# Recommendation tower: embedding lookups, pairwise field dot products, three-layer MLP

A Trainium2 kernel in raw Bass, and a series of changes to it. Each change is traced through the code, then its result is given.

The kernel handles 2048 rows as 16 tiles of 128. Seventeen small fields are looked up by one-hot matmuls into PSUM, and the vector engine picks the right candidate by a maximum; fifteen large fields are gathered by GpSimd DMAs straight into `emb`. The vector engine multiplies the field vectors pairwise into `prod`, the tensor engine turns the products and sums them (the last sums are made on the vector engine), and three matmul layers follow, with activations on the scalar engine (in the last tile partly on the vector engine). The sync engine loads most tables, the small fields' ids, dense features and weights; the scalar engine loads the other tables and the gather ids. Each engine runs its own program, and counting semaphores such as `landed`, `made`, `summed`, `picked` and `looked` order every exchange of a buffer or PSUM bank.

## The inputs

The reference program's inputs, by name, type and shape:

~~~text
dense_ctx: float32 [2048, 16]
ids: int32 [2048, 32]
tbl_0: float32 [12500, 16]
tbl_1: float32 [1000, 16]
tbl_2: float32 [1250, 16]
tbl_3: float32 [1000, 16]
tbl_4: float32 [1000, 16]
tbl_5: float32 [12500, 16]
tbl_6: float32 [1250, 16]
tbl_7: float32 [125000, 16]
tbl_8: float32 [125000, 16]
tbl_9: float32 [12500, 16]
tbl_10: float32 [12500, 16]
tbl_11: float32 [1000, 16]
tbl_12: float32 [1250, 16]
tbl_13: float32 [125000, 16]
tbl_14: float32 [1250, 16]
tbl_15: float32 [125000, 16]
tbl_16: float32 [1250, 16]
tbl_17: float32 [125000, 16]
tbl_18: float32 [1000, 16]
tbl_19: float32 [1250, 16]
tbl_20: float32 [1250, 16]
tbl_21: float32 [1250, 16]
tbl_22: float32 [1250, 16]
tbl_23: float32 [1000, 16]
tbl_24: float32 [1000, 16]
tbl_25: float32 [1250, 16]
tbl_26: float32 [12500, 16]
tbl_27: float32 [125000, 16]
tbl_28: float32 [12500, 16]
tbl_29: float32 [125000, 16]
tbl_30: float32 [125000, 16]
tbl_31: float32 [125000, 16]
W_top1: float32 [512, 512]
b_top1: float32 [512]
W_top2: float32 [512, 256]
b_top2: float32 [256]
W_top3: float32 [256, 1]
~~~

## The kernel

This version passes the check below. Parts that the changes do not touch are left out, as marked.

~~~python
from contextlib import ExitStack
import concourse.bass as bass
from concourse import mybir
P = 128
B, F, D = 2048, 32, 16
N_DENSE, H1, H2 = 16, 512, 256
N_PAIRS = F * (F - 1) // 2
TILES = B // P
CHUNKS = (N_PAIRS + N_DENSE) // P
LAST = N_PAIRS - (CHUNKS - 1) * P
F32 = mybir.dt.float32
BF16 = mybir.dt.bfloat16
F16 = mybir.dt.float16
I32 = mybir.dt.int32
ALU = mybir.AluOpType
ACT = mybir.ActivationFunctionType
AX = mybir.AxisListType
VOCABS = [12500, 1000, 1250, 1000, 1000, 12500, 1250, 125000, 125000, 12500, 12500, 1000, 1250, 125000, 1250, 125000,
          1250, 125000, 1000, 1250, 1250, 1250, 1250, 1000, 1000, 1250, 12500, 125000, 12500, 125000, 125000, 125000]
SMALL = [f for f in range(F) if VOCABS[f] == 1250] + [f for f in range(F) if VOCABS[f] == 1000]
LARGE = [f for f in range(F) if f not in SMALL]
FIELDS = SMALL + LARGE
S = len(SMALL)
TENS = sum(VOCABS[f] == 1250 for f in SMALL)
EIGHTS = S - TENS
ROWS = 125
CANDS = [VOCABS[f] // ROWS for f in SMALL]
CAND_AT = [sum(CANDS[:i]) for i in range(S + 1)]
N_CANDS = CAND_AT[S]
SLOTS = max(CANDS)
FAR = -2.0 ** 126
ROUNDS = [(0, 3), (3, 3), (6, 2), (8, 2), (10, 4), (14, 3)]
PARTS = 3
SUB = 16
EVEN = ROWS // 16 * 16
STRETCHES = [(0, 9), (9, 8)]
TURNED = 4
GROUPS = [7, 5, 3]
GROUP_AT = [S + sum(GROUPS[:g]) for g in range(len(GROUPS) + 1)]
SHIFTS = (S - 1) // 2
CIRCLES = [(GROUPS[0] - 1) // 2, (GROUPS[1] - 1) // 2, 0]
SMALL_PLACE = SHIFTS
PLACES = [SHIFTS + GROUP_AT[g] + sum(CIRCLES[:g + 1]) for g in range(len(GROUPS))]
N_PLACES = SHIFTS + F + sum(CIRCLES)
PAIR_AT = [0, S * SHIFTS]
for g_, n_ in enumerate(GROUPS):
    PAIR_AT.append(PAIR_AT[-1] + n_ * GROUP_AT[g_])
    PAIR_AT.append(PAIR_AT[-1] + n_ * (n_ - 1) // 2)
TURN_SUMS = 3
SUM_AT = TURN_SUMS * P
N_SUMS = N_PAIRS - SUM_AT
LAST_PIECES = [(1, 0, 3), (1, 3, 2), (2, 0, 1), (2, 1, 1), (2, 2, 1)]
def mlp_input_rows():
    rows = []
    def pair(i, j):
        a, b = sorted((FIELDS[i], FIELDS[j]))
        rows.append(a * (2 * F - a - 1) // 2 + b - a - 1)
# ... lines 58 to 73 left out
    return rows + list(range(N_PAIRS, N_PAIRS + N_DENSE))
def runs_of(fields):
    runs = []
    for pos, f in enumerate(fields):
        if runs and runs[-1][1] + runs[-1][2] == f:
            runs[-1][2] += 1
        else:
            runs.append([pos, f, 1])
    return runs
def dlrm_tower(nc, dense, ids, small_ids, ids_dram, tables, w1, b1, w2, b2, w3, out):
    with ExitStack() as ctx:
        def sb(name, shape, dt=F32):
            return ctx.enter_context(nc.sbuf_tensor(name, shape, dt))
        def sem(name):
            return ctx.enter_context(nc.semaphore(name))
# ... lines 89 to 99 left out
        row = sb("row", [P, 1])
        minus_row = sb("minus_row", [P, 1])
        row_ten_int = sb("row_ten_int", [P, 1], I32)
        row_ten = sb("row_ten", [P, 1])
        one = sb("one", [P, 1])
        scrap = sb("scrap", [P, 1])
        cand_int = sb("cand_int", [P, SLOTS], I32)
        field_int = sb("field_int", [P, TENS, SLOTS], I32)
        place_int = sb("place_int", [P, TENS * SLOTS], I32)
        same_field = sb("same_field", [P, TENS * SLOTS])
        same_place = sb("same_place", [P, TENS * SLOTS])
        others = sb("others", [P, TENS * SLOTS], BF16)
        far_ten = sb("far_ten", [P, TENS * D * SLOTS], BF16)
        far_eight = sb("far_eight", [P, EIGHTS * D * CANDS[TENS]], BF16)
        tenth = sb("tenth", [P, TILES, F], I32)
# ... lines 115 to 132 left out
        bank = ctx.enter_context(nc.psum_tensor("bank", [P, 8, 512], F32))
        Z_BANK, E_BANK, H1_BANK, H2_BANK, LOOK_BANK = 0, 2, 3, 5, 6
        Y_COL = 2 * P
        END_H1_BANK, END_H2_BANK = (3, 4, 6, 7), (5, 0)
        CAND_BANK, CAND_COL = 3, 400
        WAKE_BANK, WAKES = 5, 12
        TURN_BANK = [(6, 7), (3, 4), (5, 3), (4, 5)]
        first_ids_loaded = sem("first_ids_loaded")
        ids_loaded = sem("ids_loaded")
        flat_loaded = sem("flat_loaded")
        w_loaded = sem("w_loaded")
        dense_loaded = [sem(f"dense_loaded{i}") for i in range(2)]
        ident_zeroed = sem("ident_zeroed")
        ident_ready = sem("ident_ready")
        ident_bf_ready = sem("ident_bf_ready")
        iotas_made = sem("iotas_made")
        ones_made = sem("ones_made")
        consts_made = sem("consts_made")
        row_steps = sem("row_steps")
        others_steps = sem("others_steps")
# ... lines 153 to 165 left out
        first_onehot = sem("first_onehot")
        distance_made = sem("distance_made")
        onehot_made = sem("onehot_made")
        looked = sem("looked")
        picked = sem("picked")
        wrapped = sem("wrapped")
        landed = [[sem(f"landed{g}_{i}") for i in range(2)] for g in range(len(GROUPS))]
        last_landed = [sem(f"last_landed{i}") for i in range(len(LAST_PIECES))]
        e_copied = sem("e_copied")
        made = sem("made")
        last_made = sem("last_made")
        summed = sem("summed")
        z_summed = sem("z_summed")
        z_copied = sem("z_copied")
# ... lines 180 to 190 left out
        def cols_of(r):
            first, n = ROUNDS[r]
            return slice(CAND_AT[first] * D, CAND_AT[first + n] * D)
        def width_of(r):
            first, n = ROUNDS[r]
            return (CAND_AT[first + n] - CAND_AT[first]) * D
        def emb_at(t, place, n):
            return emb[:, bass.ds(t, 1), place * D:(place + n) * D]
        def strided(a, dims):
            return bass.AP(tensor=a.tensor, offset=a.offset, ap=[a.ap[0]] + dims)
        SMALL_STEP, GROUP0_STEP, CIRCLE0_STEP, GROUP1_STEP, CIRCLE1_STEP, BANK_STEP, LAST_STEP = range(7)
        GROUP_STEPS = [GROUP0_STEP, GROUP1_STEP, BANK_STEP]
        STEPS = 7
        COPIES = 3
        LAST_TILE = TILES - 1
        def steps_done(t, step):
            return STEPS * t + step + 1
        def copies_done(t, copy):
            return COPIES * t + copy + 1
        def chunks_done(t, c):
            return CHUNKS * t + c + 1
        SUMS = 2
        def sums_done(t, k):
            return SUMS * t + k + 1
        def rounds_done(t, r):
            return len(ROUNDS) * t + r + 1
        def stretches_done(t, k):
            return len(STRETCHES) * (t - 1) + k + 1
        block = ctx.enter_context(nc.Block())
        def load_tables(eng, r, skip=0, count=None):
            first, n = ROUNDS[r]
            for i in range(first + skip, first + (count or n)):
                rows = tables[SMALL[i]].rearrange("(p x) d -> p (x d)", x=CANDS[i])
                at = slice(CAND_AT[i] * D, CAND_AT[i + 1] * D)
                eng.dma_start(tab[0:EVEN, at], rows[0:EVEN, :]).then_inc(tab_loaded[r], 16)
                eng.dma_start(tab[EVEN:ROWS, at], rows[EVEN:ROWS, :]).then_inc(tab_loaded[r], 16)
        @block.sync
        def _(sp):
            sp.dma_start(ids_flat[:], small_ids.rearrange("f (p n) -> p f n", n=SUB)).then_inc(flat_loaded, 16)
            load_tables(sp, 0)
            def load_gids(t):
                sp.dma_start(gids[:, t % 2, :], scratch[t * S * P:(t + 1) * S * P].rearrange("(o x) -> o x", o=1)
                             .to_broadcast([P, S * P])).then_inc(gids_loaded[t % 2], 16)
            def load_dense(t):
                sp.dma_start(z_last[:, t % 2, N_SUMS:N_SUMS + N_DENSE], dense_v[:, t, :]
                             ).then_inc(dense_loaded[t % 2], 16)
            sp.wait_ge(groups_steps, 4)
            sp.dma_start(scratch.rearrange("(p x) -> p x", p=P), groups_f16[:].rearrange("p f n -> p (f n)")
                         ).then_inc(groups_stored, 16)
            load_tables(sp, 2)
            load_tables(sp, 4, 0, 2)
            sp.wait_ge(groups_stored, 16)
            load_gids(0)
            load_tables(sp, 4, 2)
            load_tables(sp, 5)
            load_gids(1)
            load_dense(0)
            load_dense(1)
            sp.dma_start(w1_sb[:], w1.rearrange("(c p) n -> p c n", p=P)).then_inc(w_loaded, 16)
            sp.dma_start(w2_sb[:], w2.rearrange("(c p) n -> p c n", p=P)).then_inc(w_loaded, 16)
            sp.dma_start(w3_sb[:], w3).then_inc(w_loaded, 16)
            sp.dma_start(b1_sb[:], b1).then_inc(w_loaded, 16)
            sp.dma_start(b2_sb[:], b2).then_inc(w_loaded, 16)
            sp.wait_ge(first_onehot, 1)
            load_gids(2)
            for t in range(2, TILES):
                if t + 1 < TILES:
                    sp.wait_ge(distance_made, stretches_done(t - 1, len(STRETCHES) - 1))
                    load_gids(t + 1)
                sp.wait_ge(summed, chunks_done(t - 2, CHUNKS - 1))
                load_dense(t)
            out_row = out.rearrange("b o -> o b")
            sp.wait_ge(y_copied, TILES)
            sp.dma_start(out_row[:, 0:LAST_TILE * P], y[:, 0:LAST_TILE * P]).then_inc(stored, 16)
            sp.wait_ge(y_copied, TILES + 1)
            sp.dma_start(out_row[:, LAST_TILE * P:B], y[:, LAST_TILE * P:B]).then_inc(stored, 16)
            sp.wait_ge(stored, 32)
        @block.gpsimd
        def _(pool):
            nc.gpsimd.iota(row_int[:], pattern=[[1, 1]], base=0, channel_multiplier=1).then_inc(iotas_made, 1)
            nc.gpsimd.iota(cand_int[:], pattern=[[1, SLOTS]], base=0, channel_multiplier=0).then_inc(iotas_made, 1)
            nc.gpsimd.iota(field_int[:], pattern=[[1, TENS], [0, SLOTS]], base=0, channel_multiplier=0
                           ).then_inc(iotas_made, 1)
            nc.gpsimd.iota(place_int[:], pattern=[[1, TENS * SLOTS]], base=0, channel_multiplier=0
                           ).then_inc(iotas_made, 1)
            nc.gpsimd.memset(ident[:], 0.0).then_inc(ident_zeroed, 1)
            pool.wait_ge(ident_zeroed, 1)
            nc.gpsimd.affine_select(out=ident[:], in_=ident[:], compare_op=ALU.not_equal, fill=1.0, base=0,
                                    pattern=[[-1, P]], channel_multiplier=1).then_inc(ident_ready, 1)
            pool.wait_ge(first_ids_loaded, 16)
            for t in range(TILES):
                if t == 1:
                    pool.wait_ge(ids_loaded, 16)
                for g, n in enumerate(GROUPS):
                    if t >= 2:
                        pool.wait_ge(made, steps_done(t - 2, GROUP_STEPS[g]))
                    for i in range(n):
                        f = FIELDS[GROUP_AT[g] + i]
                        at = (PLACES[g] + i) * D
                        done = landed[g][t % 2]
                        if t == LAST_TILE:
                            for k, (group, first, count) in enumerate(LAST_PIECES):
                                if group == g and first <= i < first + count:
                                    done = last_landed[k]
                        nc.gpsimd.indirect_dma_start(
                            emb[:, t, at:at + D], None, tables[f],
                            bass.IndirectOffsetOnAxis(ap=idx[:, t, f:f + 1], axis=0)
                        ).then_inc(done, 16)
        @block.vector
        def _(dve):
            nc.vector.memset(one[:], 1.0).then_inc(ones_made, 1)
            nc.vector.memset(y[:, 0:1], 0.0).then_inc(y_copied, 1)
            nc.vector.memset(y[:, 1:2], 0.0).then_inc(h1_done, 2)
            dve.wait_ge(iotas_made, 4)
            nc.vector.tensor_copy(row[:], row_int[:]).then_inc(row_steps, 1)
            nc.vector.tensor_scalar(minus_row[:], row_int[:], -1.0, None, ALU.mult).then_inc(consts_made, 1)
            nc.vector.tensor_copy(bank[:, CAND_BANK, CAND_COL:CAND_COL + SLOTS], cand_int[:]).then_inc(consts_made, 1)
            nc.vector.tensor_scalar(row_ten_int[:], row_int[:], 6554, None, ALU.mult).then_inc(row_steps, 1)
            dve.wait_ge(row_steps, 2)
            nc.vector.tensor_scalar(row_ten_int[:], row_ten_int[:], 16, None, ALU.logical_shift_right
                                    ).then_inc(row_steps, 1)
            dve.wait_ge(row_steps, 3)
            nc.vector.tensor_copy(row_ten[:], row_ten_int[:]).then_inc(row_steps, 1)
# ... lines 314 to 321 left out
            for far, fields, n in ((far_ten, TENS, SLOTS), (far_eight, EIGHTS, CANDS[TENS])):
                nc.vector.tensor_copy(far[:].rearrange("p (f d c) -> p f d c", d=D, c=n),
                                      strided(others[:], [[SLOTS, fields], [0, D], [1, n]])).then_inc(others_steps, 1)
            dve.wait_ge(ident_ready, 1)
            nc.vector.tensor_copy(ident_bf[:], ident[:]).then_inc(ident_bf_ready, 1)
# ... lines 327 to 360 left out
            dve.wait_ge(ids_loaded, 16)
            dve.wait_ge(consts_made, 2)
            candidates(0, TURNED, 0)
            def rest_after_first(r):
                dve.wait_ge(tab_copied, 2 * r + 2)
                left = bank[0:ROWS, r, 0:width_of(r)]
                nc.vector.tensor_tensor(left, left, parts[:, 0, cols_of(r)], ALU.subtract).then_inc(first_rest, 1)
            def third_part(r):
                dve.wait_ge(second_part, r + 1)
                nc.vector.tensor_tensor(parts[:, 2, cols_of(r)], bank[0:ROWS, r, 0:width_of(r)],
                                        parts[:, 1, cols_of(r)], ALU.subtract).then_inc(parts_made, 1)
            def onehot_of_first():
                dve.wait_ge(gids_loaded[0], 16)
                nc.vector.tensor_scalar(onehot[:, 0, :, :].rearrange("p f (j n) -> p f j n", n=SUB),
                                        gids[0:ROWS, 0, :].rearrange("p (j f n) -> p f j n", f=S, n=SUB),
                                        row[0:ROWS, :], None, ALU.is_equal).then_inc(first_onehot, 1)
            def pick(t, r, look_bank=None):
                dve.wait_ge(looked, rounds_done(t, r))
                first, n = ROUNDS[r]
                from_bank = LOOK_BANK + r % 2 if look_bank is None else look_bank
                nc.vector.tensor_reduce(
                    emb_at(t, SMALL_PLACE + first, n).rearrange("p a x -> p (a x)"),
                    bank[:, from_bank, 0:width_of(r)].rearrange("p (x c) -> p x c", c=CANDS[first]),
                    AX.X, ALU.max).then_inc(picked, 1)
            def small_products(t, after=True):
                dve.wait_ge(e_copied, copies_done(t, 0))
                dve.wait_ge(wrapped, t + 1)
                if after:
                    dve.wait_ge(summed, chunks_done(t - 1, 1))
                nc.vector.tensor_tensor(
                    prod[:, 0:PAIR_AT[1] * D].rearrange("p (k x) -> p k x", k=SHIFTS),
                    strided(bank[:, E_BANK, 0:S * D], [[0, SHIFTS], [1, S * D]]),
                    strided(emb_at(t, 0, SHIFTS + S), [[D, SHIFTS], [1, S * D]]), ALU.mult).then_inc(made, 1)
            def group_with_before(t, g, first, n):
                a = GROUP_AT[g]
                at = PAIR_AT[1 + 2 * g] + first * a
                return nc.vector.tensor_tensor(
                    prod[:, at * D:(at + n * a) * D].rearrange("p (j i d) -> p j i d", j=n, d=D),
                    strided(emb_at(t, PLACES[g] + first, n), [[D, n], [0, a], [1, D]]),
                    strided(bank[:, E_BANK, 0:a * D], [[0, n], [D, a], [1, D]]), ALU.mult)
            def circle(t, g):
                a, n, k = GROUP_AT[g], GROUPS[g], CIRCLES[g]
                at = PAIR_AT[2 + 2 * g]
                return nc.vector.tensor_tensor(
                    prod[:, at * D:(at + k * n) * D].rearrange("p (k x) -> p k x", k=k),
                    strided(bank[:, E_BANK, a * D:(a + n) * D], [[0, k], [1, n * D]]),
                    strided(emb_at(t, PLACES[g] - k, k + n), [[D, k], [1, n * D]]), ALU.mult)
            def last_group_inside(t):
                g = len(GROUPS) - 1
                at = PAIR_AT[2 + 2 * g]
                for k in range(1, GROUPS[g]):
                    n = GROUPS[g] - k
                    last = nc.vector.tensor_tensor(
                        prod[:, at * D:(at + n) * D],
                        strided(emb_at(t, PLACES[g], n), [[1, n * D]]),
                        strided(emb_at(t, PLACES[g] + k, n), [[1, n * D]]), ALU.mult)
                    at += n
                return last
            def sum_pairs(t, place, first, end):
                nc.vector.tensor_reduce(z_last[:, place, first - SUM_AT:end - SUM_AT],
                                        prod[:, first * D:end * D].rearrange("p (a d) -> p a d", d=D),
                                        AX.X, ALU.add).then_inc(z_summed, 1)
            def window(t, place, lands, before=1, look=True, last=False):
                small_products(t, before > 0)
                if before == 0:
                    candidates(TURNED, TILES, 3)
                if look:
                    pick(t + 1, 0)
                    pick(t + 1, 1)
                dve.wait_ge(landed[0][place], lands * 16 * GROUPS[0])
                group_with_before(t, 0, 0, GROUPS[0]).then_inc(made, 1)
                if look:
                    pick(t + 1, 2)
                    pick(t + 1, 3)
                dve.wait_ge(e_copied, copies_done(t, 1))
                if before > 0:
                    dve.wait_ge(summed, chunks_done(t - 1, TURN_SUMS - 1))
                    dve.wait_ge(z_summed, sums_done(t - 1, 1))
                circle(t, 0).then_inc(made, 1)
                if last:
                    return
                dve.wait_ge(landed[1][place], lands * 16 * GROUPS[1])
                group_with_before(t, 1, 0, GROUPS[1]).then_inc(made, 1)
                if look:
                    pick(t + 1, 4)
                    pick(t + 1, 5)
                dve.wait_ge(e_copied, copies_done(t, 2))
                circle(t, 1).then_inc(made, 1)
                dve.wait_ge(made, steps_done(t, CIRCLE1_STEP))
                if before > 1:
                    dve.wait_ge(summed, chunks_done(t - 2, CHUNKS - 1))
                sum_pairs(t, place, SUM_AT, PAIR_AT[5])
                dve.wait_ge(landed[2][place], lands * 16 * GROUPS[2])
                group_with_before(t, 2, 0, GROUPS[2]).then_inc(made, 1)
                last_group_inside(t).then_inc(made, 1)
                dve.wait_ge(made, steps_done(t, LAST_STEP))
                sum_pairs(t, place, PAIR_AT[5], N_PAIRS)
            def last_fields(t, place):
                def piece(k):
                    g, first, n = LAST_PIECES[k]
                    dve.wait_ge(last_landed[k], 16 * n)
                    return group_with_before(t, g, first, n)
                row2 = GROUP_AT[2]
                dve.wait_ge(summed, chunks_done(t - 2, CHUNKS - 1))
                piece(0)
                piece(1).then_inc(made, 1)
                dve.wait_ge(e_copied, copies_done(t, 2))
                circle(t, 1)
# ... lines 469 to 497 left out
            for k, n in enumerate((1, 3)):
                dve.wait_ge(h1_ready, 4 * t + n + 1)
                nc.vector.tensor_scalar(h1T[:, n, :], bank[:, END_H1_BANK[n], 0:P], b1_sb[:, n:n + 1], 0.0,
                                        ALU.add, ALU.max).then_inc(h1_end, 1)
            dve.wait_ge(h2_ready, t + 2)
            nc.vector.tensor_scalar(h2T[:, 1, :], bank[:, END_H2_BANK[1], 0:P], b2_sb[:, 1:2], 0.0,
                                    ALU.add, ALU.max).then_inc(h2_end, 1)
        @block.tensor
        def _(pe):
            n_masks = len(runs_of(SMALL[0:TENS])) + len(runs_of(SMALL[TENS:S]))
            def wake():
                for k in range(WAKES):
                    mm = nc.tensor.matmul(bank[:, WAKE_BANK, :], ident_bf[:], far_ten[:, 0:512], start=True, stop=True)
                mm.then_inc(awake, 1)
            def turn_masks(k):
                for b, rows, first in ((TURN_BANK[k][0], TENS * SLOTS, 0),
                                       (TURN_BANK[k][1], EIGHTS * SLOTS, TENS * SLOTS)):
                    for i in range(TURNED):
                        mm = nc.tensor.matmul(bank[0:rows, b, i * P:(i + 1) * P],
                                              mask[:, k * TURNED + i, first:first + rows], ident_bf[:],
                                              start=True, stop=True)
                    mm.then_inc(mask_turned, 1)
            def look_up(t, place, r, look_bank=None):
                first, n = ROUNDS[r]
                to_bank = LOOK_BANK + r % 2 if look_bank is None else look_bank
                for i in range(first, first + n):
                    at = (CAND_AT[i] - CAND_AT[first]) * D
                    w = CANDS[i] * D
                    named, far, field, rows = ((named_ten, far_ten, i, TENS * SLOTS) if i < TENS else
                                               (named_eight, far_eight, i - TENS, EIGHTS * SLOTS))
                    look = bank[:, to_bank, at:at + w]
                    nc.tensor.matmul(look, named[0:rows, bass.ts(t, P)], far[0:rows, field * w:(field + 1) * w],
                                     start=True, stop=False)
                    for k in range(PARTS):
                        mm = nc.tensor.matmul(look, onehot[:, place, i, :],
                                              parts[:, k, CAND_AT[i] * D:CAND_AT[i + 1] * D],
                                              start=False, stop=(k == PARTS - 1))
                mm.then_inc(looked, 1)
            def look_up_rounds(t, place, rounds):
                for r in rounds:
                    if r == 0:
                        pe.wait_ge(onehot_made, stretches_done(t, len(STRETCHES) - 1))
                    pe.wait_ge(picked, rounds_done(t, r) - 2)
                    look_up(t, place, r)
            def sum_chunk(t, place, c, step):
                pe.wait_ge(made, steps_done(t, step))
                v = prod[:, c * P * D:(c + 1) * P * D].rearrange("p (a d) -> p d a", d=D)
                for d in range(D):
                    mm = nc.tensor.matmul(bank[:, Z_BANK + place, c * P:(c + 1) * P], v[:, d, :], ident[:],
                                          start=(d == 0), stop=(d == D - 1), is_transpose=True)
                mm.then_inc(summed, 1)
            def turn(place, c):
                at = (c - TURN_SUMS) * P
                nc.tensor.matmul(bank[:, Z_BANK + place, c * P:(c + 1) * P], z_last[:, place, at:at + P], ident[:],
                                 start=True, stop=True, is_transpose=True).then_inc(summed, 1)
            def turn_sums(t, place, loads):
                pe.wait_ge(z_summed, sums_done(t, SUMS - 1))
                pe.wait_ge(dense_loaded[place], loads * 16)
                turn(place, 3)
            def layer1(t, place, n):
                if n == 0:
                    pe.wait_ge(z_copied, t + 1)
                pe.wait_ge(h1_done, 4 * t + n + 1)
                for c in range(CHUNKS):
                    mm = nc.tensor.matmul(bank[:, H1_BANK + n % 2, 0:P], w1_sb[:, c, n * P:(n + 1) * P],
                                          zT[:, place, c, :], start=(c == 0), stop=(c == CHUNKS - 1))
                mm.then_inc(h1_ready, 1)
            def layer2(t):
                pe.wait_ge(y_copied, t + 1)
                pe.wait_ge(h1_done, 4 * t + 4 + 2)
                for m in range(H2 // P):
                    for c in range(H1 // P):
                        mm = nc.tensor.matmul(bank[:, H2_BANK, m * P:(m + 1) * P], w2_sb[:, c, m * P:(m + 1) * P],
                                              h1T[:, c, :], start=(c == 0), stop=(c == H1 // P - 1))
                mm.then_inc(h2_ready, 1)
            def layer3(t):
                pe.wait_ge(h2_done, 2 * t + 2)
                for c in range(H2 // P):
                    mm = nc.tensor.matmul(bank[0:1, H2_BANK, Y_COL:Y_COL + P], w3_sb[:, c:c + 1],
                                          h2T[:, c, :], start=(c == 0), stop=(c == H2 // P - 1))
                mm.then_inc(y_ready, 1)
            def window(t, place, loads, before=2, look=True, ahead=True):
                if before > 0:
                    sum_chunk(t - 1, 1 - place, 2, GROUP1_STEP)
                    turn_sums(t - 1, 1 - place, loads)
                if before > 1:
                    layer2(t - 2)
                if before > 0:
                    layer1(t - 1, 1 - place, 0)
                if before > 1:
                    layer3(t - 2)
                if look:
                    look_up_rounds(t + 1, 1 - place, (2, 3))
                sum_chunk(t, place, 0, SMALL_STEP)
                if before > 0:
                    layer1(t - 1, 1 - place, 1)
                else:
                    pe.wait_ge(masks_made, 2 * n_masks)
                    turn_masks(1)
                if look:
                    look_up_rounds(t + 1, 1 - place, (4, 5))
                if before == 0:
                    pe.wait_ge(named_made, 3)
                    turn_masks(2)
                sum_chunk(t, place, 1, CIRCLE0_STEP)
                if before > 0:
                    layer1(t - 1, 1 - place, 2)
                else:
                    pe.wait_ge(named_made, 6)
                    turn_masks(3)
                if ahead:
                    look_up_rounds(t + 2, place, (0,))
                if before > 0:
                    layer1(t - 1, 1 - place, 3)
                if ahead:
                    look_up_rounds(t + 2, place, (1,))
            pe.wait_ge(masks_made, n_masks)
            pe.wait_ge(ident_bf_ready, 1)
            turn_masks(0)
            pe.wait_ge(others_steps, 5)
            wake()
            pe.wait_ge(first_onehot, 1)
            pe.wait_ge(named_made, 2)
            for r in range(len(ROUNDS)):
                pe.wait_ge(parts_made, r + 1)
                look_up(0, 0, r, look_bank=r)
            look_up_rounds(1, 1, (0, 1))
            pe.wait_ge(ident_ready, 1)
            pe.wait_ge(w_loaded, 80)
            window(0, 0, 0, before=0)
            pe.wait_ge(named_made, 8)
            window(1, 1, 1, before=1)
            with pe.Fori(0, (TILES - 4) // 2) as j:
                window(2 * j + 2, 0, j + 1)
                window(2 * j + 3, 1, j + 2)
            window(TILES - 2, 0, TILES // 2 - 1, ahead=False)
            t = LAST_TILE
            sum_chunk(t - 1, 0, 2, GROUP1_STEP)
# ... lines 636 to 644 left out
            layer2(t - 1)
            pe.wait_ge(picked, rounds_done(t, len(ROUNDS) - 1))
            def add_chunks(chunks):
                for c in chunks:
                    for n in range(H1 // P):
                        mm = nc.tensor.matmul(bank[:, END_H1_BANK[n], 0:P], w1_sb[:, c, n * P:(n + 1) * P],
                                              zT[:, 1, c, :], start=(c == 0), stop=(c == CHUNKS - 1))
                        if c == CHUNKS - 1:
                            mm.then_inc(h1_ready, 1)
# ... lines 654 to 659 left out
            pe.wait_ge(z_summed, sums_done(t, 1))
            pe.wait_ge(dense_loaded[1], TILES // 2 * 16)
            turn(1, 3)
            pe.wait_ge(z_copied, t + 3)
# ... lines 664 to 683 left out
        def _(act):
            def second_part_of(r):
                act.wait_ge(first_rest, r + 1)
                nc.scalar.copy(parts[:, 1, cols_of(r)], bank[0:ROWS, r, 0:width_of(r)]).then_inc(second_part, 1)
            def first_part_of(r):
                act.wait_ge(tab_loaded[r], 2 * 16 * ROUNDS[r][1])
                c = CANDS[ROUNDS[r][0]]
                nc.scalar.copy(bank[0:ROWS, r, 0:width_of(r)].rearrange("p (f d c) -> p f d c", d=D, c=c),
                               tab[:, cols_of(r)].rearrange("p (f c d) -> p f d c", d=D, c=c)
                               ).then_inc(tab_copied, 1)
                act.wait_ge(tab_copied, 2 * r + 1)
                nc.scalar.copy(parts[:, 0, cols_of(r)], bank[0:ROWS, r, 0:width_of(r)]).then_inc(tab_copied, 1)
            def copy_named(k):
                for i, (named, rows) in enumerate(((named_ten, TENS * SLOTS), (named_eight, EIGHTS * SLOTS))):
                    act.wait_ge(mask_turned, 2 * k + i + 1)
                    nc.scalar.copy(named[0:rows, k * TURNED * P:(k + 1) * TURNED * P],
                                   bank[0:rows, TURN_BANK[k][i], :]).then_inc(named_made, 1)
            def distances(t, place, k, loads, after=True):
                first, n = STRETCHES[k]
                if k == 0:
                    act.wait_ge(gids_loaded[place], 16 * loads)
                    if after:
                        act.wait_ge(onehot_made, stretches_done(t - 1, len(STRETCHES) - 1))
                nc.scalar.activation(
                    distance[:, first * P:(first + n) * P].rearrange("p (f j n) -> p f j n", f=n, n=SUB),
                    gids[0:ROWS, place, :].rearrange("p (j f n) -> p f j n", f=S, n=SUB)[:, first:first + n, :, :],
                    ACT.Abs, bias=minus_row[0:ROWS, :]).then_inc(distance_made, 1)
            def onehots(t, place, k, after_look=True):
                first, n = STRETCHES[k]
                act.wait_ge(distance_made, stretches_done(t, k))
                if after_look and k == 0:
                    act.wait_ge(looked, rounds_done(t - 2, len(ROUNDS) - 1))
                nc.scalar.activation(onehot[:, place, first:first + n, :].rearrange("p f b -> p (f b)"),
                                     distance[:, first * P:(first + n) * P],
                                     ACT.Relu, bias=one[0:ROWS, :], scale=-1.0).then_inc(onehot_made, 1)
            def wrap(t):
                act.wait_ge(picked, rounds_done(t, len(ROUNDS) - 1))
                nc.scalar.copy(emb_at(t, 0, SHIFTS).rearrange("p a x -> p (a x)"),
                               emb_at(t, SMALL_PLACE + S - SHIFTS, SHIFTS).rearrange("p a x -> p (a x)")
                               ).then_inc(wrapped, 1)
            def copy_small(t, after=True):
                if after:
                    act.wait_ge(made, steps_done(t - 1, BANK_STEP))
                nc.scalar.copy(bank[:, E_BANK, 0:S * D], emb_at(t, SMALL_PLACE, S).rearrange("p a x -> p (a x)")
                               ).then_inc(e_copied, 1)
            def copy_group(t, g, read_step):
                act.wait_ge(made, steps_done(t, read_step))
                a, n, k = GROUP_AT[g], GROUPS[g], CIRCLES[g]
                nc.scalar.copy(bank[:, E_BANK, a * D:(a + n) * D],
                               emb_at(t, PLACES[g], n).rearrange("p a x -> p (a x)"))
                nc.scalar.copy(emb_at(t, PLACES[g] - k, k).rearrange("p a x -> p (a x)"),
                               emb_at(t, PLACES[g] + n - k, k).rearrange("p a x -> p (a x)")).then_inc(e_copied, 1)
            def copy_z(t, place):
                act.wait_ge(summed, chunks_done(t, CHUNKS - 1))
                nc.scalar.copy(zT[:, place, :, :],
                               bank[:, Z_BANK + place, :].rearrange("p (c b) -> p c b", c=CHUNKS)
                               ).then_inc(z_copied, 1)
            def relu1(t, n):
                act.wait_ge(h1_ready, 4 * t + n + 1)
                nc.scalar.activation(h1T[:, n, :], bank[:, H1_BANK + n % 2, 0:P], ACT.Relu,
                                     bias=b1_sb[:, n:n + 1]).then_inc(h1_done, 1)
            def relu2(t, m):
                act.wait_ge(h2_ready, t + 1)
                nc.scalar.activation(h2T[:, m, :], bank[:, H2_BANK, m * P:(m + 1) * P], ACT.Relu,
                                     bias=b2_sb[:, m:m + 1]).then_inc(h2_done, 1)
            def copy_y(t):
                act.wait_ge(y_ready, t + 1)
                act.nop(nofuse=True)
                nc.scalar.copy(y[0:1, bass.ts(t, P)], bank[0:1, H2_BANK, Y_COL:Y_COL + P]).then_inc(y_copied, 1)
            def window(t, place, loads, before=2, look=True, ahead=True):
                if ahead:
                    distances(t + 2, place, 0, loads)
                    distances(t + 2, place, 1, loads)
                if before > 0:
                    copy_z(t - 1, 1 - place)
                if before > 1:
                    relu2(t - 2, 0)
                    relu2(t - 2, 1)
                if before > 0:
                    relu1(t - 1, 0)
                if ahead:
                    onehots(t + 2, place, 0)
                copy_group(t, 0, GROUP0_STEP)
                if before == 0:
                    copy_named(1)
                if ahead:
                    onehots(t + 2, place, 1)
                if before > 0:
                    relu1(t - 1, 1)
                else:
                    copy_named(2)
                copy_group(t, 1, GROUP1_STEP)
                if before == 0:
                    copy_named(3)
                if look:
                    wrap(t + 1)
                if before > 0:
                    relu1(t - 1, 2)
                    relu1(t - 1, 3)
                if before > 1:
                    copy_y(t - 2)
                if look:
                    copy_small(t + 1)
            act.dma_start(idx[:, 0, :], ids[:, 0, :]).then_inc(first_ids_loaded, 16)
            act.dma_start(idx[:, 1:TILES, :], ids[:, 1:TILES, :]).then_inc(ids_loaded, 16)
            act.wait_ge(ones_made, 1)
            nc.scalar.activation(scrap[:], one[:], ACT.Relu)
            load_tables(act, 1)
            load_tables(act, 3)
            for r in range(len(ROUNDS)):
                if r == len(ROUNDS) - 1:
                    act.wait_ge(awake, 1)
                first_part_of(r)
                if r > 0:
                    second_part_of(r - 1)
                if r == 1:
                    copy_named(0)
            second_part_of(len(ROUNDS) - 1)
            act.wait_ge(consts_made, 1)
            distances(1, 1, 0, 1, after=False)
            distances(1, 1, 1, 1, after=False)
            wrap(0)
            copy_small(0, after=False)
            onehots(1, 1, 0, after_look=False)
            onehots(1, 1, 1, after_look=False)
            act.wait_ge(w_loaded, 80)
            window(0, 0, 2, before=0)
            window(1, 1, 2, before=1)
            with act.Fori(0, (TILES - 4) // 2) as j:
                window(2 * j + 2, 0, j + 3)
                window(2 * j + 3, 1, j + 3)
            window(TILES - 2, 0, 0, ahead=False)
            t = LAST_TILE
            relu2(t - 2, 0)
            relu2(t - 2, 1)
# ... lines 819 to 825 left out
            def copy_end(c, n):
                act.wait_ge(summed, chunks_done(t, c + n - 1))
                nc.scalar.copy(zT[:, 1, c:c + n, :],
                               bank[:, Z_BANK + 1, c * P:(c + n) * P].rearrange("p (c b) -> p c b", c=n)
                               ).then_inc(z_copied, 1)
# ... lines 831 to 837 left out
            for n in (0, 2):
                act.wait_ge(h1_ready, 4 * t + n + 1)
                nc.scalar.activation(h1T[:, n, :], bank[:, END_H1_BANK[n], 0:P], ACT.Relu,
                                     bias=b1_sb[:, n:n + 1]).then_inc(h1_done, 1)
            act.wait_ge(h2_ready, t + 1)
            nc.scalar.activation(h2T[:, 0, :], bank[:, END_H2_BANK[0], 0:P], ACT.Relu,
                                 bias=b2_sb[:, 0:1]).then_inc(h2_done, 1)
            copy_y(t)
def kernel(**inputs):
# ... lines 847 to 851 left out
    def given(name, a):
        a = np.ascontiguousarray(a)
        arrays[name] = a
        return nc.dram_tensor(name, a.shape, mybir.dt.from_np(a.dtype), kind="ExternalInput").ap()
# ... lines 856 to 864 left out
    args["ids_dram"] = nc.dram_tensor("small_ids_f16", (2, len(SMALL), B), F16, kind="Internal").ap()
    out = nc.dram_tensor("y_out", (B, 1), F32, kind="ExternalOutput").ap()
# ... lines 867 to 870 left out
~~~

## The check

Each version is built for the chip and then run in the instruction-level simulator with its race detector on. The run must end, and the outputs must be finite and agree with the reference within bounds. A version can fail by a data race (a PSUM bank conflict among them), a semaphore race, a deadlock, NaN or inf, wrong values, a read of memory that it has not written, or a refusal by the build. The simulator fills memory that was never written with NaN and refuses most reads of bytes that still belong to an earlier tile.

## Change 1, to the kernel above

~~~diff
--- before.py
+++ after.py
@@ -199,7 +199,6 @@
         def strided(a, dims):
             return bass.AP(tensor=a.tensor, offset=a.offset, ap=[a.ap[0]] + dims)
         SMALL_STEP, GROUP0_STEP, CIRCLE0_STEP, GROUP1_STEP, CIRCLE1_STEP, BANK_STEP, LAST_STEP = range(7)
-        GROUP_STEPS = [GROUP0_STEP, GROUP1_STEP, BANK_STEP]
         STEPS = 7
         COPIES = 3
         LAST_TILE = TILES - 1
@@ -283,7 +282,7 @@
                     pool.wait_ge(ids_loaded, 16)
                 for g, n in enumerate(GROUPS):
                     if t >= 2:
-                        pool.wait_ge(made, steps_done(t - 2, GROUP_STEPS[g]))
+                        pool.wait_ge(landed[g][t % 2], t // 2 * 16 * n)
                     for i in range(n):
                         f = FIELDS[GROUP_AT[g] + i]
                         at = (PLACES[g] + i) * D
~~~

The change makes each group of gathers from tile 2 on wait for `landed[g][t % 2]`, the group's gathers two tiles earlier, in place of a step of `made`. Two things are to be checked: whether gathers into `emb[:, t, ...]` overwrite nothing that a product or copy still reads, and whether `landed[g][t % 2]` reaches `t // 2 * 16 * n` from earlier tiles' gathers alone.

The gathers write `emb[:, t, at:at + D]` with t itself running from 0 to 15, and `emb_at` takes `bass.ds(t, 1)`, again with no modulus. Tile t therefore shares no byte with tile t - 2, whose products the `made` wait used to protect. Within a tile the gathers fill places 28-34, 37-41 and 42-44; `copy_group` writes places 25-27 and 35-36, `pick` writes 8-24 and `wrap` writes 0-7. Nothing that is read gets overwritten by a gather, and products still wait on `landed` or `last_landed` before reading.

When the pool reaches group g of tile t, it has issued t // 2 earlier tiles of that parity, each with n gathers of 16 increments. That is exactly `t // 2 * 16 * n`; tile 15 needs tiles 1 to 13, seven of them. The tile's own gathers of the group come after the wait, so the count comes from earlier gathers alone, here and in the vector engine's wait for the same count in tile t - 2, and they need no further permission to finish.

Verdict: it passes the check.

Result: the version passed the check.

## Change 2, on top of change 1

~~~diff
--- before.py
+++ after.py
@@ -103,6 +103,7 @@
         row_ten = sb("row_ten", [P, 1])
         one = sb("one", [P, 1])
         scrap = sb("scrap", [P, 1])
+        pace = sb("pace", [P, P])
         cand_int = sb("cand_int", [P, SLOTS], I32)
         field_int = sb("field_int", [P, TENS, SLOTS], I32)
         place_int = sb("place_int", [P, TENS * SLOTS], I32)
@@ -295,6 +296,8 @@
                             emb[:, t, at:at + D], None, tables[f],
                             bass.IndirectOffsetOnAxis(ap=idx[:, t, f:f + 1], axis=0)
                         ).then_inc(done, 16)
+                        if t < LAST_TILE:
+                            nc.gpsimd.memset(pace[:], 0.0)
         @block.vector
         def _(dve):
             nc.vector.memset(one[:], 1.0).then_inc(ones_made, 1)
~~~

The change adds a buffer `pace` and issues a GpSimd memset of all of it after every gather except those of the last tile. Two things are to be checked: whether successive memsets of `pace` are ordered as the race detector requires for writes to the same bytes, and whether `pace` fits in SBUF beside the other buffers.

Tile 0 issues 15 gathers, and the only pool waits inside the loop stand under `t == 1` and `t >= 2`. After each gather now comes `nc.gpsimd.memset(pace[:], 0.0)`, which covers all 128 x 128 elements and carries no `then_inc`. Between two such memsets stands one gather, whose increment the pool does not wait for there. The kernel's own two writes of `ident` are separated by `pool.wait_ge(ident_zeroed, 1)`; the writes of `pace` have no such line. A later write of `pace` therefore follows an earlier one with no semaphore between them, which is a data race for the detector.

Both writes store zeros and no line reads `pace`, so no output value depends on the order; the check fails the missing order all the same.

`pace` takes 128 * 4 = 512 bytes of each partition, against about 208 KiB usable. Its size does not decide the outcome.

Verdict: it fails with a data race.

Result: the version failed with a data race.

~~~text
RaceCondition: Single-core race (core 0)
WRITE(pace) without proper synchronization with prior op WRITE(pace) which is Pool instruction #13, but this WRITE is only synchronized with Pool instructions through #10.
Prior Instruction I-165 :  PL Memset out=[dt.float32@pace_set:[[128, 128], [1, 128]]] mode=Const constant=0 
Current Instruction I-169 :  PL Memset out=[dt.float32@pace_set:[[128, 128], [1, 128]]] mode=Const constant=0 
~~~

## Change 3, to the kernel above

~~~diff
--- before.py
+++ after.py
@@ -37,6 +37,8 @@
 TURNED = 4
 GROUPS = [7, 5, 3]
 GROUP_AT = [S + sum(GROUPS[:g]) for g in range(len(GROUPS) + 1)]
+RUN = 3
+LEAVE_STEPS = 6
 SHIFTS = (S - 1) // 2
 CIRCLES = [(GROUPS[0] - 1) // 2, (GROUPS[1] - 1) // 2, 0]
 SMALL_PLACE = SHIFTS
@@ -169,6 +171,7 @@
         looked = sem("looked")
         picked = sem("picked")
         wrapped = sem("wrapped")
+        leave = sem("leave")
         landed = [[sem(f"landed{g}_{i}") for i in range(2)] for g in range(len(GROUPS))]
         last_landed = [sem(f"last_landed{i}") for i in range(len(LAST_PIECES))]
         e_copied = sem("e_copied")
@@ -216,6 +219,17 @@
             return len(ROUNDS) * t + r + 1
         def stretches_done(t, k):
             return len(STRETCHES) * (t - 1) + k + 1
+        RUNS = len(LARGE) // RUN
+        def leaves_given(t, run):
+            return RUNS * (t - 1) + run + 1
+        def landing(t, run):
+            g = max(g for g in range(len(GROUPS)) if S + run * RUN >= GROUP_AT[g])
+            i = S + run * RUN - GROUP_AT[g]
+            if t == LAST_TILE:
+                for k, (group, first, count) in enumerate(LAST_PIECES):
+                    if group == g and first <= i < first + count:
+                        return last_landed[k], 16 * (i - first + 1)
+            return landed[g][t % 2], 16 * (t // 2 * GROUPS[g] + i + 1)
         block = ctx.enter_context(nc.Block())
         def load_tables(eng, r, skip=0, count=None):
             first, n = ROUNDS[r]
@@ -253,12 +267,29 @@
             sp.dma_start(b2_sb[:], b2).then_inc(w_loaded, 16)
             sp.wait_ge(first_onehot, 1)
             load_gids(2)
+            def give_leave(t, run):
+                done, value = landing(t, run - 1) if run else landing(t - 1, RUNS - 1)
+                sp.wait_ge(done, value)
+                for _ in range(LEAVE_STEPS - 1):
+                    sp.nop(nofuse=True)
+                sp.nop(nofuse=True).then_inc(leave, 1)
+            for run in range(RUNS):
+                if run == 2:
+                    sp.wait_ge(distance_made, stretches_done(1, len(STRETCHES) - 1))
+                    load_gids(3)
+                give_leave(1, run)
             for t in range(2, TILES):
-                if t + 1 < TILES:
-                    sp.wait_ge(distance_made, stretches_done(t - 1, len(STRETCHES) - 1))
-                    load_gids(t + 1)
-                sp.wait_ge(summed, chunks_done(t - 2, CHUNKS - 1))
-                load_dense(t)
+                if t + 2 < TILES:
+                    sp.wait_ge(distance_made, stretches_done(t, len(STRETCHES) - 1))
+                    load_gids(t + 2)
+                if t > 2:
+                    sp.wait_ge(summed, chunks_done(t - 3, CHUNKS - 1))
+                    load_dense(t - 1)
+                for run in range(RUNS):
+                    if t == LAST_TILE and run == 2:
+                        sp.wait_ge(summed, chunks_done(t - 2, CHUNKS - 1))
+                        load_dense(t)
+                    give_leave(t, run)
             out_row = out.rearrange("b o -> o b")
             sp.wait_ge(y_copied, TILES)
             sp.dma_start(out_row[:, 0:LAST_TILE * P], y[:, 0:LAST_TILE * P]).then_inc(stored, 16)
@@ -292,6 +323,9 @@
                             for k, (group, first, count) in enumerate(LAST_PIECES):
                                 if group == g and first <= i < first + count:
                                     done = last_landed[k]
+                        place = GROUP_AT[g] + i - S
+                        if t > 0 and place % RUN == 0:
+                            pool.wait_ge(leave, leaves_given(t, place // RUN))
                         nc.gpsimd.indirect_dma_start(
                             emb[:, t, at:at + D], None, tables[f],
                             bass.IndirectOffsetOnAxis(ap=idx[:, t, f:f + 1], axis=0)
~~~

The change releases gathers from tile 1 on in runs of three through a semaphore `leave`, which the sync engine increments after a wait on `landed` or `last_landed`, and moves the `load_gids` and `load_dense` calls. Two things are to be checked: whether each value from `landing` identifies completed gathers while others increment the same semaphore, and whether no wait before `give_leave` depends on gathers it withholds.

`give_leave(1, 0)` waits on `landing(t - 1, RUNS - 1)`, which is `landing(0, 4)`. S + 4 * 3 = 29 equals `GROUP_AT[2]`, so g = 2 and i = 0, and the pair returned is `landed[2][0]` with 16 * (0 + 0 + 1) = 16. Tile 0 puts three gathers on that semaphore, 16 increments each, and the pool waits for nothing between them, so it climbs to 48.

By the Trainium skill, "DMA: Bandwidth & Descriptors", all 16 engines post one increment per such DMA, and a later DMA in flight can fill an earlier one's count. The value 16 can be any mix of the three, so the sync engine's first leave rests on a semaphore race. On a chip only the pacing would vary, since the products still wait for full counts.

The other waits close no circle. In round t they ask for `distance_made` of tile t and `summed` of tile t - 3, or t - 2 in the last round. The gathers behind these belong to tiles up to t - 2, released in earlier rounds.

Verdict: it fails with a semaphore race.

Result: the version failed with a semaphore race.

~~~text
SemaphoreRace: SP (I-92) waits for semaphore $144 landed2_0 >= 16, which can be met by Pool (I-725) (incremented it to 16) and also by Pool (I-731) (incremented it to 48): on hardware the wait may pass after either.
~~~

## Change 4, on top of change 1

~~~diff
--- before.py
+++ after.py
@@ -769,44 +769,41 @@
                     onehots(t + 2, place, 1)
                 if before > 0:
                     relu1(t - 1, 1)
-                else:
-                    copy_named(2)
                 copy_group(t, 1, GROUP1_STEP)
-                if before == 0:
-                    copy_named(3)
                 if look:
                     wrap(t + 1)
                 if before > 0:
                     relu1(t - 1, 2)
                     relu1(t - 1, 3)
+                if look:
+                    copy_small(t + 1)
                 if before > 1:
                     copy_y(t - 2)
-                if look:
-                    copy_small(t + 1)
             act.dma_start(idx[:, 0, :], ids[:, 0, :]).then_inc(first_ids_loaded, 16)
             act.dma_start(idx[:, 1:TILES, :], ids[:, 1:TILES, :]).then_inc(ids_loaded, 16)
+            load_tables(act, 1)
+            load_tables(act, 3)
             act.wait_ge(ones_made, 1)
             nc.scalar.activation(scrap[:], one[:], ACT.Relu)
-            load_tables(act, 1)
-            load_tables(act, 3)
             for r in range(len(ROUNDS)):
-                if r == len(ROUNDS) - 1:
-                    act.wait_ge(awake, 1)
                 first_part_of(r)
                 if r > 0:
                     second_part_of(r - 1)
-                if r == 1:
+                if r == 2:
                     copy_named(0)
             second_part_of(len(ROUNDS) - 1)
             act.wait_ge(consts_made, 1)
             distances(1, 1, 0, 1, after=False)
             distances(1, 1, 1, 1, after=False)
+            onehots(1, 1, 0, after_look=False)
+            onehots(1, 1, 1, after_look=False)
             wrap(0)
             copy_small(0, after=False)
-            onehots(1, 1, 0, after_look=False)
-            onehots(1, 1, 1, after_look=False)
+            copy_named(1)
+            copy_named(2)
             act.wait_ge(w_loaded, 80)
             window(0, 0, 2, before=0)
+            copy_named(3)
             window(1, 1, 2, before=1)
             with act.Fori(0, (TILES - 4) // 2) as j:
                 window(2 * j + 2, 0, j + 3)
~~~

The change reorders the scalar engine's start and window, moving `copy_named` calls, the first `onehots` and `copy_small`, and drops its wait on `awake`. Two things are to be checked: whether `first_part_of` writes its last bank only after `wake` is done with `WAKE_BANK`, and whether every `copy_named(k)` reads `TURN_BANK[k]` while it holds the result of `turn_masks(k)`.

`wake` sends 12 matmuls to `bank[:, WAKE_BANK, :]`, all of bank 5 on 128 partitions. `first_part_of(5)` copies `tab` into `bank[0:ROWS, r, 0:width_of(r)]`, which is bank 5, 125 partitions, 384 columns. The diff deletes `act.wait_ge(awake, 1)`. Of the waits left ahead of that copy, those on `tab_loaded` (round 5's at 96) are met by DMAs, `ones_made` and `first_rest` by the vector engine, `tab_copied` by the scalar engine itself, and `mask_turned` at 2 in `copy_named(0)` by the tensor engine. The tensor engine raises the last in `turn_masks(0)`, before `wake()`, and `wake()` stands behind `others_steps`. In the printed lines neither write waits for the other, so two engines write one bank and the same quadrants unordered. By the Trainium skill, "PSUM — Partial Sum Buffer", the chip does not arbitrate; it raises a collision error and mostly drops the scalar engine's write.

`copy_named(k)` waits for `mask_turned` at 2k + 1 and 2k + 2. The next writers wait in turn: `turn_masks(2)` reuses bank 3 after `named_made` 3, `turn_masks(3)` reuses banks 4 and 5 after 6, and `window(1, 1, 1, before=1)` starts after 8. This place does not hold: `window(0, 0, 2, before=0)` still calls `copy_named(1)`, now after `copy_named(2)`, when bank 3 holds the result of `turn_masks(2)`.

Verdict: it fails with a data race.

Result: the version failed with a data race.

~~~text
PsumBankConflict: PSUM bank conflict (core 0): Activation WRITE(bank) and the earlier PE WRITE(bank) both use PSUM bank 5, partitions 0-31, and nothing orders them: the earlier instruction is PE instruction #20 and engine Activation is only synchronized with PE instructions through #8. Two engines may not access one 2048-byte PSUM bank within the same 32-partition quadrant at the same time, reads included and whether or not their bytes overlap (here partitions 0-127 on PE and 0-124 on Activation): the bank is one single-ported RAM per partition and the hardware does not arbitrate. On trn2 the NEFF runs to completion and NRT reports TRAINIUM_NC_ERROR_TYPE_PSUM_COLLISION (NRT_EXEC_COMPLETED_WITH_ERR, code 1004), a colliding read can return corrupted data and a colliding Activation or DVE write is mostly dropped; measured for every pairing of a PE write, an Activation read or write and a DVE read or write in one block, clean across quadrants and across banks. Order the two with a semaphore wait, or put them on different banks. (neuron-cc's scheduler fences such pairs, in a pass concourse does not run; Tile serializes the accesses to each PSUM bank.)
[cut]
~~~

## Change 5, to the kernel above

~~~diff
--- before.py
+++ after.py
@@ -37,6 +37,8 @@
 TURNED = 4
 GROUPS = [7, 5, 3]
 GROUP_AT = [S + sum(GROUPS[:g]) for g in range(len(GROUPS) + 1)]
+RUNS = [(0, 0, 4), (0, 4, 3), (1, 0, 3), (1, 3, 2), (2, 0, 3)]
+LEAVE_STEPS = 6
 SHIFTS = (S - 1) // 2
 CIRCLES = [(GROUPS[0] - 1) // 2, (GROUPS[1] - 1) // 2, 0]
 SMALL_PLACE = SHIFTS
@@ -169,7 +171,8 @@
         looked = sem("looked")
         picked = sem("picked")
         wrapped = sem("wrapped")
-        landed = [[sem(f"landed{g}_{i}") for i in range(2)] for g in range(len(GROUPS))]
+        leave = sem("leave")
+        landed = [[sem(f"landed{r}_{i}") for i in range(2)] for r in range(len(RUNS))]
         last_landed = [sem(f"last_landed{i}") for i in range(len(LAST_PIECES))]
         e_copied = sem("e_copied")
         made = sem("made")
@@ -216,6 +219,17 @@
             return len(ROUNDS) * t + r + 1
         def stretches_done(t, k):
             return len(STRETCHES) * (t - 1) + k + 1
+        def leaves_given(t, r):
+            return len(RUNS) * (t - 1) + r + 1
+        def run_landed(t, r):
+            group, first, n = RUNS[r]
+            if t == LAST_TILE and (group, first, n) in LAST_PIECES:
+                return last_landed[LAST_PIECES.index((group, first, n))], 16 * n
+            return landed[r][t % 2], 16 * n * (t // 2 + 1)
+        def wait_landed(dve, g, place, lands):
+            for r, (group, first, n) in enumerate(RUNS):
+                if group == g:
+                    dve.wait_ge(landed[r][place], lands * 16 * n)
         block = ctx.enter_context(nc.Block())
         def load_tables(eng, r, skip=0, count=None):
             first, n = ROUNDS[r]
@@ -253,12 +267,29 @@
             sp.dma_start(b2_sb[:], b2).then_inc(w_loaded, 16)
             sp.wait_ge(first_onehot, 1)
             load_gids(2)
+            def give_leave(t, r):
+                done, value = run_landed(t, r - 2) if r > 1 else run_landed(t - 1, len(RUNS) + r - 2)
+                sp.wait_ge(done, value)
+                for _ in range(LEAVE_STEPS - 1):
+                    sp.nop(nofuse=True)
+                sp.nop(nofuse=True).then_inc(leave, 1)
+            for r in range(len(RUNS)):
+                if r == 2:
+                    sp.wait_ge(distance_made, stretches_done(1, len(STRETCHES) - 1))
+                    load_gids(3)
+                give_leave(1, r)
             for t in range(2, TILES):
-                if t + 1 < TILES:
-                    sp.wait_ge(distance_made, stretches_done(t - 1, len(STRETCHES) - 1))
-                    load_gids(t + 1)
-                sp.wait_ge(summed, chunks_done(t - 2, CHUNKS - 1))
-                load_dense(t)
+                if t + 2 < TILES:
+                    sp.wait_ge(distance_made, stretches_done(t, len(STRETCHES) - 1))
+                    load_gids(t + 2)
+                if t > 2:
+                    sp.wait_ge(summed, chunks_done(t - 3, CHUNKS - 1))
+                    load_dense(t - 1)
+                for r in range(len(RUNS)):
+                    if t == LAST_TILE and r == 2:
+                        sp.wait_ge(summed, chunks_done(t - 2, CHUNKS - 1))
+                        load_dense(t)
+                    give_leave(t, r)
             out_row = out.rearrange("b o -> o b")
             sp.wait_ge(y_copied, TILES)
             sp.dma_start(out_row[:, 0:LAST_TILE * P], y[:, 0:LAST_TILE * P]).then_inc(stored, 16)
@@ -281,13 +312,15 @@
             for t in range(TILES):
                 if t == 1:
                     pool.wait_ge(ids_loaded, 16)
-                for g, n in enumerate(GROUPS):
-                    if t >= 2:
+                for r, (g, start, fields) in enumerate(RUNS):
+                    if t >= 2 and start == 0:
                         pool.wait_ge(made, steps_done(t - 2, GROUP_STEPS[g]))
-                    for i in range(n):
+                    if t >= 1:
+                        pool.wait_ge(leave, leaves_given(t, r))
+                    for i in range(start, start + fields):
                         f = FIELDS[GROUP_AT[g] + i]
                         at = (PLACES[g] + i) * D
-                        done = landed[g][t % 2]
+                        done = landed[r][t % 2]
                         if t == LAST_TILE:
                             for k, (group, first, count) in enumerate(LAST_PIECES):
                                 if group == g and first <= i < first + count:
@@ -427,7 +460,7 @@
                 if look:
                     pick(t + 1, 0)
                     pick(t + 1, 1)
-                dve.wait_ge(landed[0][place], lands * 16 * GROUPS[0])
+                wait_landed(dve, 0, place, lands)
                 group_with_before(t, 0, 0, GROUPS[0]).then_inc(made, 1)
                 if look:
                     pick(t + 1, 2)
@@ -439,7 +472,7 @@
                 circle(t, 0).then_inc(made, 1)
                 if last:
                     return
-                dve.wait_ge(landed[1][place], lands * 16 * GROUPS[1])
+                wait_landed(dve, 1, place, lands)
                 group_with_before(t, 1, 0, GROUPS[1]).then_inc(made, 1)
                 if look:
                     pick(t + 1, 4)
@@ -450,7 +483,7 @@
                 if before > 1:
                     dve.wait_ge(summed, chunks_done(t - 2, CHUNKS - 1))
                 sum_pairs(t, place, SUM_AT, PAIR_AT[5])
-                dve.wait_ge(landed[2][place], lands * 16 * GROUPS[2])
+                wait_landed(dve, 2, place, lands)
                 group_with_before(t, 2, 0, GROUPS[2]).then_inc(made, 1)
                 last_group_inside(t).then_inc(made, 1)
                 dve.wait_ge(made, steps_done(t, LAST_STEP))
~~~

The change splits the gathers into five `RUNS` with their own `landed` semaphores, and has the sync engine release each run from tile 1 on through `leave` once the run two before has landed. Two things are to be checked: whether every wait on `landed` counts only completed gathers of its run, and whether the sync engine's waits before each `give_leave` can be met without gathers still withheld.

`run_landed` asks for 16 * n * (t // 2 + 1), every gather of one run over the tiles of that parity up to t. Tile t + 2 can add to that semaphore only after its own leave, which the sync engine gives later. `wait_landed` asks for every run of a group; tile t + 2 passes `pool.wait_ge(made, ...)` at `start == 0` only after the vector engine is past that wait, and the group's second run follows on the pool's queue. In tile 15 the sync engine asks for runs 0 to 2: `landed[0][1]` at 512, `landed[1][1]` at 384 and `last_landed[0]` at 48. All are full counts.

Leave r needs the run two before, released two leaves earlier; the first needs run 3 of tile 0, at 32, which takes no leave. In round t, `distance_made` of tile t follows scalar copies of tile t - 3, and `summed` concerns tile t - 3, or t - 2 in the last round. Those tiles were released in earlier rounds. The same waits keep the moved loads off data still in use: `load_gids(t + 2)` reuses the half of tile t, and `load_dense` the half of the tile whose `summed` it awaits. The sync engine gives 75 leaves, and `leaves_given(15, 4)` is 75.

Verdict: it passes the check.

Result: the version passed the check.

## Change 6, on top of change 1

~~~diff
--- before.py
+++ after.py
@@ -37,6 +37,7 @@
 TURNED = 4
 GROUPS = [7, 5, 3]
 GROUP_AT = [S + sum(GROUPS[:g]) for g in range(len(GROUPS) + 1)]
+PACES = [sum(GROUPS[:g]) for g in range(len(GROUPS))]
 SHIFTS = (S - 1) // 2
 CIRCLES = [(GROUPS[0] - 1) // 2, (GROUPS[1] - 1) // 2, 0]
 SMALL_PLACE = SHIFTS
@@ -103,6 +104,7 @@
         row_ten = sb("row_ten", [P, 1])
         one = sb("one", [P, 1])
         scrap = sb("scrap", [P, 1])
+        pace = sb("pace", [P, 2, SUB])
         cand_int = sb("cand_int", [P, SLOTS], I32)
         field_int = sb("field_int", [P, TENS, SLOTS], I32)
         place_int = sb("place_int", [P, TENS * SLOTS], I32)
@@ -142,6 +144,7 @@
         flat_loaded = sem("flat_loaded")
         w_loaded = sem("w_loaded")
         dense_loaded = [sem(f"dense_loaded{i}") for i in range(2)]
+        paced = sem("paced")
         ident_zeroed = sem("ident_zeroed")
         ident_ready = sem("ident_ready")
         ident_bf_ready = sem("ident_bf_ready")
@@ -295,6 +298,9 @@
                             emb[:, t, at:at + D], None, tables[f],
                             bass.IndirectOffsetOnAxis(ap=idx[:, t, f:f + 1], axis=0)
                         ).then_inc(done, 16)
+                        if t < LAST_TILE:
+                            nc.gpsimd.memset(pace[:, (t * len(LARGE) + PACES[g] + i) % 2, :], 0.0).then_inc(paced, 1)
+                            pool.wait_ge(paced, t * len(LARGE) + PACES[g] + i + 1)
         @block.vector
         def _(dve):
             nc.vector.memset(one[:], 1.0).then_inc(ones_made, 1)
~~~

The change follows every gather before the last tile with a GpSimd memset of one of two halves of a new buffer `pace`, which increments `paced`, and a wait for that increment. Two things are to be checked: whether each memset of a half of `pace` is ordered after the previous write to it, and whether `paced` reaches every value that the pool waits for.

The memsets are numbered k = t * 15 + `PACES[g]` + i with `PACES` = [0, 7, 12], so k runs from 0 to 224 over tiles 0 to 14 without a gap. Memset k writes half k % 2, last written by memset k - 2. Behind every memset stands `pool.wait_ge(paced, ...)` for its own number plus one, and the increment is attached to the memset. By the Trainium skill, "PSUM — Partial Sum Buffer", an update attached to an engine instruction fires on its completion. Memset k is therefore issued only after memset k - 1, and so also k - 2, has completed, and no other line touches `pace`.

`paced` is raised only by these memsets, one each, so after memset k the count is k + 1, exactly the value awaited. One memset is outstanding at a time, so no other increment can meet the wait, and the memset itself waits for no semaphore. The last value is 14 * 15 + 12 + 2 + 1 = 225 from 225 increments. Tile 15 issues neither memset nor wait.

Verdict: it passes the check.

Result: the version passed the check.
